# A change to a kernel

A Trainium2 kernel in raw Bass. Each change is traced through the code before it is run; then its result is given, and at the end why.

## The inputs

From the reference program:

~~~python
kernel_name = 'mk_vit_tower_cls_d2_tok_img768_r4_572872'
~~~

The reference program's inputs, by name, type and shape:

~~~text
x: float32 [32, 3, 112, 112]
cls_tok: float32 [1, 1, 192]
L0_tok_W: float32 [192, 768]
L0_attn_V_w: float32 [16, 192]
L0_attn_U_w: float32 [192, 16]
L0_attn_E1_w: float32 [64, 192]
L0_attn_E1_b: float32 [64]
L0_attn_E2_w: float32 [3, 64]
L0_attn_E2_b: float32 [3]
L0_attn_a_base: float32 [192]
L0_attn_a_delta: float32 [192]
L0_attn_C_w: float32 [192, 192]
L0_attn_G_w: float32 [192, 192]
L0_attn_G_b: float32 [192]
L0_ffn_Wg: float32 [192, 8]
L0_ffn_W1: float32 [8, 192, 768]
L0_ffn_b1: float32 [8, 768]
L0_ffn_W2: float32 [8, 768, 192]
L0_ffn_b2: float32 [8, 192]
L1_attn_Wqr: float32 [192, 192]
L1_attn_Wqi: float32 [192, 192]
L1_attn_Wkr: float32 [192, 192]
L1_attn_Wki: float32 [192, 192]
L1_attn_Wv: float32 [192, 192]
L1_ffn_enc_w: float32 [192, 64]
L1_ffn_enc_b: float32 [64]
L1_ffn_sw_w: float32 [64, 8]
L1_ffn_sw_b: float32 [8]
L1_ffn_w1: float32 [8, 192, 64]
L1_ffn_b1: float32 [8, 64]
L1_ffn_w2: float32 [8, 64, 192]
L1_ffn_b2: float32 [8, 192]
~~~

## The kernel

This version passes the check below. Parts that the changes do not touch are left out, as marked.

~~~python
from contextlib import ExitStack
import concourse.bass as bass
from concourse import mybir
ALU = mybir.AluOpType
ACT = mybir.ActivationFunctionType
AX = mybir.AxisListType
F32 = mybir.dt.float32
I32 = mybir.dt.int32
P = 128
B, T, D = 32, 50, 192
FG = 96
HALF = 64
CB = 8
CT = CB * T
CW = CB * HALF
TILES = CB // 2
CHUNKS = B // CB
NT = B // 2
KC = 6
E = 8
# ... lines 21 to 23 left out
HEADS, DH = 12, 16
HG = 3
EPS = 1e-5
HW = 2 * T
VW = DH + 1
SCALE2 = 1.0 / DH
SLOTS = 14 * P
MOE_TILES = 2 * B * T // P + E - 1
# ... lines 32 to 36 left out
def build(nc, A, out):
    with ExitStack() as ctx:
        here = [SBUF_START]
        def sb(name, shape, dt=F32):
            size = 4
            for n in shape[1:]:
                size *= n
            t = nc.alloc_sbuf_tensor_at(name, shape, dt, offset=here[0])
            here[0] += -(-size // 32) * 32
            return t
        def sem(name):
            return ctx.enter_context(nc.semaphore(name))
# ... lines 49 to 52 left out
        ps = ctx.enter_context(nc.psum_tensor("ps", [P, 8, 512], F32))
# ... lines 54 to 71 left out
        ident = sb("ident", [P, P])
        neg_half = sb("neg_half", [P, TILES])
        eps = sb("eps", [P, TILES])
        to_kk = sb("to_kk", [P, P])
        def two(name, shape, dt=F32):
            return [sb(f"{name}{u}", shape, dt) for u in range(2)]
        stats = two("stats", [P, TILES, 6])
        meanvar = two("meanvar", [P, TILES, 2])
        rstd = two("rstd", [P, TILES])
        carrier = two("carrier", [P, 9])
        pool_carrier = two("pool_carrier", [P, 3])
# ... lines 83 to 94 left out
        valid = sb("valid", [P, 1])
        skip = sb("skip", [P, 1])
        region = sb("region", [P, E])
        next_row = sb("next_row", [P, E])
# ... lines 99 to 103 left out
        rank = two("rank", [P, TILES, E])
        others = two("others", [P, TILES, E])
        chosen = two("chosen", [P, TILES, E])
        before = two("before", [P, TILES + 1, E])
        row_of = two("row_of", [P, TILES, E])
        row_sum = two("row_sum", [P, 2, TILES])
        rows = two("rows", [P, 2, TILES], I32)
        all_first = sb("all_first", [P, NT, E])
        all_second = sb("all_second", [P, NT, E])
# ... lines 113 to 121 stand in the diff
        ones_e = sb("ones_e", [P, E])
        tiles_to = sb("tiles_to", [P, E])
        tile_expert = sb("tile_expert", [P, MOE_TILES + 2])
# ... lines 125 to 168 left out
        vals = two("vals", [P, CB, HEADS // 2, 2, VW])
        xeT = two("xeT", [R1 + 1, CW])
        assert here[0] <= experts_at
        sc = two("sc", [P, TILES * HEADS, HALF])
        kk = two("kk", [P, HG, CB, 2, T])
        y_first = two("y_first", [P, TILES, D])
        y_second = two("y_second", [P, TILES, D])
        squares = two("squares", [P, HEADS, 2, T])
        sc_max = two("sc_max", [P, TILES * HEADS])
        probsT = two("probsT", [P, HEADS // 2, P])
        inv_sum = two("inv_sum", [P, HEADS])
        ctx_tok = two("ctx_tok", [P, TILES, D])
# ... lines 181 to 191 left out
        ys_dram = nc.dram_tensor("ys_dram", (MOE_TILES * P, D), F32, kind="Internal").ap()
# ... lines 193 to 204 left out
        route_step = sem("route_step")
        chosen_done = sem("chosen_done")
# ... lines 207 to 216 stand in the diff
        tails_zero = sem("tails_zero")
        table_step = sem("table_step")
# ... lines 219 to 234 left out
        ys_done = sem("ys_done")
# ... lines 236 to 242 stand in the diff
        logits_in_psum = sem("logits_in_psum")
# ... lines 244 to 255 left out
        kk_act_done = sem("kk_act_done")
        kk_dve_done = sem("kk_dve_done")
        scores_in_psum = sem("scores_in_psum")
        squares_done = sem("squares_done")
        sc2_done = sem("sc2_done")
        sc2_max_done = sem("sc2_max_done")
# ... lines 262 to 264 left out
        exp_done = sem("exp_done")
        pT_in_psum = sem("pT_in_psum")
        pT_act_done = sem("pT_act_done")
        pT_dve_done = sem("pT_dve_done")
        ctx_in_psum = sem("ctx_in_psum")
        inv_sum_done = sem("inv_sum_done")
        ctx_scaled = sem("ctx_scaled")
# ... lines 272 to 290 left out
        out_ready = sem("out_ready")
# ... lines 292 to 305 left out
        gated_done = sem("gated_done")
# ... lines 307 to 313 stand in the diff
            return bass.AP(ap.tensor, ap.offset, [list(ap.ap[0]), [0, n], *map(list, ap.ap[1:])])
        def count(cc, u):
            return 2 * cc + u + 1
        def chunk_of(buf, cc, u):
            return buf[:, bass.ds((2 * cc + u) * TILES, TILES), :]
        def tile_of(buf, cc, u, i):
            return buf[:, bass.ds((2 * cc + u) * TILES + i, 1), :].rearrange("p i d -> p (i d)")
        def spread(ap, n):
            return bass.AP(ap.tensor, ap.offset, [*map(list, ap.ap), [0, n]])
# ... lines 323 to 336 left out
        def tokv(slot, width=D):
# ... lines 338 to 340 left out
        with nc.Block() as block:
            @block.sync
            def _(sp):
# ... lines 344 to 361 left out
                sp.dma_start(xs_dram[NULL_ROW:NULL_ROW + P, :], zeros[:, :]).then_inc(null_zero, 16)
                sp.wait_ge(patch_done, CHUNKS)
                for dst, src in late_loads:
                    sp.dma_start(dst, src).then_inc(late_in, 16)
                sp.wait_ge(off_done, 1)
# ... lines 367 to 377 stand in the diff
                    row = sp.value_load(load_row_int[0:1, v:v + 1], min_val=0, max_val=ROWS - P)
                    sp.dma_start(xs[v][:, :], xs_dram[bass.ds(row, P), :]).then_inc(xs_in, 16)
                with sp.Fori(0, MOE_TILES // 2) as tt:
# ... lines 381 to 388 left out
                sp.wait_ge(xs_in, 16 * (MOE_TILES + 2))
                for c in range(CHUNKS):
                    sp.wait_ge(out_ready, c + 1)
                    for half in range(2):
# ... lines 393 to 399 stand in the diff
                nc.gpsimd.memset(eps[:, :], EPS)
                nc.gpsimd.memset(ident[:, :], 0.0).then_inc(ident_zero, 1)
# ... lines 402 to 420 left out
                def inverse_deviation(norm, u, n):
                    pool.wait_ge(var_done[norm], n)
                    nc.gpsimd.tensor_tensor(rstd[u][:, :], meanvar[u][:, :, 1], eps[:, :],
                                            ALU.add).then_inc(eps_added[norm], 1)
                    pool.wait_ge(eps_added[norm], n)
                    nc.gpsimd.tensor_tensor(rstd[u][:, :], rstd[u][:, :], neg_half[:, :],
                                            ALU.pow).then_inc(rstd_done[norm], 1)
                with pool.Fori(0, CHUNKS // 2) as cc:
# ... lines 429 to 431 left out
                    for u in range(2):
                        pool.wait_ge(rows_done, count(cc, u))
                        nc.gpsimd.tensor_tensor(pool_carrier[u][:, 0:1], eps[:, 0:1], eps[:, 0:1], ALU.add)
                        for i in range(TILES):
                            for k in range(2):
                                nc.gpsimd.indirect_dma_start(
                                    out=xs_dram[:, :], out_offset=bass.IndirectOffsetOnAxis(ap=rows[u][:, k, i:i + 1], axis=0),
                                    in_=x2_tok[u][:, i, :], in_offset=None, bounds_check=ROWS - 1,
                                    oob_is_err=False).then_inc(scattered[u], 16)
                    for u in range(2):
                        pool.wait_ge(scattered[u], MOVES * cc + MOVES)
                        nc.gpsimd.tensor_tensor(pool_carrier[u][:, 2:3], eps[:, 0:1], eps[:, 0:1],
                                                ALU.add).then_inc(x2_moved, 1)
                pool.wait_ge(x2_moved, MOVED0 + CHUNKS)
                pool.wait_ge(table_done, 1)
                for u in range(2):
# ... lines 448 to 468 stand in the diff
                pe.wait_ge(ident_done, 1)
                def turn(norm, u, banks, n):
                    pe.wait_ge(x_done[norm], n)
# ... lines 472 to 478 left out
                with pe.Fori(0, CHUNKS // 2) as cc:
                    X = [0, 4]
                    Y = [2, 6]
                    for u in range(2):
                        pe.wait_ge(patches_in[u], 16 * cc + 16)
                        for i in range(TILES):
                            dst = tokv(X[u])[:, i // 2, i % 2, :]
# ... lines 486 to 588 left out
                pe.wait_ge(late_const, 1)
# ... lines 590 to 598 stand in the diff
                        for j in range(HG):
# ... lines 600 to 617 left out
                    for u in range(2):
                        pe.wait_ge(q_done, 3 * (2 * cc + u) + 3)
                        pe.wait_ge(k_done, 3 * (2 * cc + u) + 3)
                        for j in range(HG):
                            if j == 2:
                                pe.wait_ge(v_low_done, count(cc, u))
# ... lines 624 to 676 stand in the diff
                        mm.then_inc(enc_in_psum, 1)
# ... lines 678 to 707 left out
            def _(act):
# ... lines 709 to 756 left out
                with act.Fori(0, MOE_TILES // 2) as tt:
# ... lines 758 to 762 left out
                    for v in range(2):
                        act.wait_ge(hidT_in_psum, HIDT0 + 2 * tt + v + 1)
                        act.wait_ge(ys_in_psum, YSP0 + 2 * tt + v - 1)
                        nc.scalar.copy(hidT[v][:, 0:3, :], ps[:, 4 + 2 * v, 0:3 * P].rearrange("p (m t) -> p m t", m=3)
                                       ).then_inc(hidT_act_done, 1)
                    for v in range(2):
# ... lines 769 to 775 stand in the diff
                        for j in range(HG):
                            act.wait_ge(q_in_psum, 3 * (2 * cc + u) + j + 1)
                            nc.scalar.copy(seqs(q[u][:, j, :]), packed(ps[:, W[u] + (2, 0, 2)[j], 0:CT])).then_inc(q_done, 1)
                        act.wait_ge(v_in_psum, count(cc, u))
                        for bank in range(2):
                            last = nc.scalar.copy(
                                vals[u][0:HALF, 4 * bank:4 * bank + 4, :, 0, 0:DH],
                                ps[0:HALF, W[u] + bank, 0:4 * FG].rearrange("p (s h d) -> p s h d", s=4, d=DH))
                        last.then_inc(v_low_done, 1)
                    for u in range(2):
# ... lines 786 to 813 stand in the diff
                        act.wait_ge(enc_in_psum, count(cc, u))
                        nc.scalar.activation(seqs(xeT[u][0:R1, :]), packed(ps[0:R1, W[u] + 2, 0:CT]), ACT.Identity,
# ... lines 816 to 828 left out
            def _(dve):
# ... lines 830 to 856 left out
                for u in range(2):
                    nc.vector.memset(lam[u][:, :, :], 0.0)
                    nc.vector.memset(zT[u][:, :], 0.0)
# ... lines 860 to 866 stand in the diff
                nc.vector.tensor_scalar(half_e2_b[:, :], e2_b[:, :], 0.5, None, ALU.mult).then_inc(lam_coef_done, 1)
                dve.wait_ge(tanh_done, 1)
                nc.vector.tensor_scalar(lam_scale[:, :], tanh_delta[:, :], 0.25, None, ALU.mult).then_inc(lam_coef_done, 1)
# ... lines 870 to 872 left out
                nc.vector.tensor_scalar(lam_bias[:, :], lam_mid[:, :], 0.5, None, ALU.mult).then_inc(lam_coef_done, 1)
                def norm_stats(norm, u, src, n):
                    for i in range(TILES):
# ... lines 876 to 882 stand in the diff
                def norm_apply(norm, u, src, n):
                    dve.wait_ge(rstd_done[norm], n)
                    for i in range(TILES):
                        last = nc.vector.tensor_scalar((x2_tok if norm == 1 else x_tok)[u][:, i, :], src(i), meanvar[u][:, i, 0:1],
                                                       rstd[u][:, i:i + 1], ALU.subtract, ALU.mult)
                    last.then_inc(x_done[norm], 1)
                with dve.Fori(0, CHUNKS // 2) as cc:
# ... lines 890 to 920 left out
                    for u in range(2):
                        dve.wait_ge(h_done, count(cc, u))
                        nc.vector.tensor_copy(carrier[u][:, 4:5], gelu_y[u][:, 0, 0:1])
                        norm_stats(1, u, lambda i: tile_of(h, cc, u, i), count(cc, u))
# ... lines 925 to 930 stand in the diff
                        k = ROUTE_STEPS * (2 * cc + u)
                        dve.wait_ge(logits_in_psum, n)
                        nc.vector.tensor_reduce(r_max[u][:, :], got, AX.X, ALU.max).then_inc(route_step, 1)
# ... lines 934 to 939 left out
                        nc.vector.reciprocal(r_sum[u][:, :], r_sum[u][:, :]).then_inc(route_step, 1)
                        dve.wait_ge(route_step, k + 3)
                        nc.vector.tensor_tensor(probs[u][:, :, :], r_exp[u][:, :, :], spread(r_sum[u][:, :], E),
# ... lines 943 to 948 stand in the diff
                            nc.vector.tensor_scalar(chunk_of(all_gates, cc, u)[:, :, gate], best[u][:, :], 1.0, None,
                                                    ALU.mult)
# ... lines 951 to 969 left out
                        nc.vector.tensor_scalar(chosen[u][:, :, :], chosen[u][:, :, :], valid[:, 0:1], None,
                                                ALU.mult).then_inc(route_step, 1)
                        for i in range(TILES):
                            dve.wait_ge(route_step, k + 16 + i)
                            nc.vector.tensor_tensor(before[u][:, i + 1, :], before[u][:, i, :], chosen[u][:, i, :],
# ... lines 975 to 1002 stand in the diff
                    steps[0] += 1
                    ins.then_inc(table_step, 1)
                    dve.wait_ge(table_step, steps[0])
                dve.wait_ge(rows_done, CHUNKS)
# ... lines 1007 to 1027 left out
                for v in range(2):
                    last = nc.vector.memset(xsT[v][FG:FG + 1, :, :], 1.0)
                last.then_inc(xsT_ones, 1)
                nc.vector.memset(s_w1[FG:FG + E, 1, :], -OFF).then_inc(off_done, 1)
                linked(nc.vector.tensor_tensor(moved[:, :], tiles_to[:, :], n_tiles[:, :], ALU.subtract))
                linked(nc.vector.scalar_tensor_tensor(moved[:, :], moved[:, :], float(P), region[:, :], ALU.mult, ALU.subtract))
# ... lines 1034 to 1040 stand in the diff
                        dve.wait_ge(hid_in_psum, 2 * (2 * tt + v) + 2)
                        dve.wait_ge(hidT_in_psum, HIDT0 + 2 * tt + v - 1)
# ... lines 1043 to 1049 left out
                    for v in range(2):
                        e = dve.value_load(tile_expert_int[0:1, bass.ds(2 * tt + v, 1)], min_val=0, max_val=E - 1)
                        dve.wait_ge(ys_stored, 32 * tt + 16)
                        dve.wait_ge(ys_in_psum, YSP0 + 2 * tt + v + 1)
                        nc.vector.tensor_tensor(ys[v][:, :], ps[:, 2 * v + 1, 0:D],
                                                b2[:, bass.ds(e, 1), :].rearrange("p e d -> p (e d)"),
                                                ALU.add).then_inc(ys_done, 1)
# ... lines 1057 to 1066 stand in the diff
                    nc.vector.memset(xeT[u][R1:R1 + 1, :], 1.0)
                    nc.vector.memset(sc[u][:, :, T:HALF], 0.0)
# ... lines 1069 to 1097 stand in the diff
                            nc.vector.tensor_copy(kk[u][:, j, :, 0, :], packed(ps[:, W[u] + (3, 1, 3)[j], 0:CT])).then_inc(k_done, 1)
                        dve.wait_ge(v_in_psum, count(cc, u))
                        for bank in range(2):
                            last = nc.vector.tensor_copy(
                                vals[u][HALF:P, 4 * bank:4 * bank + 4, :, 1, 0:DH],
                                ps[HALF:P, W[u] + bank, 0:4 * FG].rearrange("p (s h d) -> p s h d", s=4, d=DH))
                        last.then_inc(v_high_done, 1)
# ... lines 1105 to 1154 stand in the diff
                        dve.wait_ge(s_logits_in_psum, n)
                        nc.vector.tensor_reduce(s_max[u][:, :], got, AX.X, ALU.max).then_inc(s_max_done, 1)
# ... lines 1157 to 1159 left out
                    for u in range(2):
# ... lines 1161 to 1166 left out
                        nc.vector.tensor_reduce(s_best[u][:, :], s_rank[u][:, :, :], AX.X, ALU.max).then_inc(s_best_done, 1)
                        dve.wait_ge(s_best_done, n)
                        nc.vector.tensor_tensor(s_onehot[u][:, :, :], s_rank[u][:, :, :], spread(s_best[u][:, :], E),
# ... lines 1170 to 1180 stand in the diff
                                tile_of(h, cc, u, i), ALU.mult, ALU.add)
                        last.then_inc(out_ready, 1)
# ... lines 1183 to 1246 left out
~~~

## The check

Each version is built for the chip and then run in the instruction-level simulator with its race detector on. The run must end, and the outputs must be finite and agree with the reference within bounds. A version can fail by a data race, a semaphore race, a deadlock, NaN or inf, wrong values, a read of memory that it has not written, or a refusal by the build. The simulator fills memory that was never written with NaN and refuses most reads of bytes that still belong to an earlier tile.

## Change 1, to the kernel above

~~~diff
--- before.py
+++ after.py
@@ -113,9 +113,9 @@
         all_rows = sb("all_rows", [P, 2, NT])
         row_move = sb("row_move", [P, 2, NT])
         moved = sb("moved", [P, E])
+        y_sum = sb("y_sum", [P, 2, NT])
         y_rows = sb("y_rows", [P, 2, NT], I32)
         all_gates = sb("all_gates", [P, NT, 2])
-        rows_now = two("rows_now", [P, 2, TILES], I32)
         counts = sb("counts", [P, E])
         steps128 = sb("steps128", [P, 13])
         n_tiles = sb("n_tiles", [P, E])
@@ -207,10 +207,10 @@
         ranks_in_psum = sem("ranks_in_psum")
         rows_done = sem("rows_done")
         off_done = sem("off_done")
+        y_rows_done = sem("y_rows_done")
         ramp_copied = sem("ramp_copied")
         row_step = sem("row_step")
         xsT_ones = sem("xsT_ones")
-        y_init = sem("y_init")
         scattered = [sem("scattered0"), sem("scattered1")]
         x2_moved = sem("x2_moved")
         null_zero = sem("null_zero")
@@ -236,7 +236,6 @@
         ys_stored = sem("ys_stored")
         vals_zero = sem("vals_zero")
         gathered = [sem("gathered0"), sem("gathered1")]
-        rows_now_done = sem("rows_now_done")
         first_added = sem("first_added")
         moe_added = sem("moe_added")
         route_bias = sem("route_bias")
@@ -307,7 +306,8 @@
         h_done = sem("h_done")
         tanh_done = sem("tanh_done")
         out_done = sem("out_done")
-        MOVED0, STORED0, OUT0, YS0, HIDT0, YSP0 = 2, 16, 16, 2, 2, 2
+        PAIRS = CHUNKS // 2
+        MOVED0, STORED0, YS0, HIDT0, YSP0 = 2, 16, 2, 2, 2
         MOVES = 2 * TILES * 16
         ROUTE_STEPS, ROW_STEPS = 21, 5
         def repeat(ap, n):
@@ -367,11 +367,11 @@
                 for e in range(E):
                     sp.dma_start(s_w1[FG + e:FG + e + 1, 1, R1 * e:R1 * e + R1], A["s_b1"][e:e + 1, :]).then_inc(late_in, 16)
                 sp.wait_ge(table_done, 1)
-                sp.wait_ge(x2_moved, MOVED0 + CHUNKS)
                 for e in range(E):
                     row = sp.value_load(next_row_int[0:1, e:e + 1], min_val=0, max_val=NULL_ROW - P)
                     sp.dma_start(xs_dram[bass.ds(row, P), :], zeros[:, :]).then_inc(tails_zero, 16)
                 sp.wait_ge(tails_zero, 16 * E)
+                sp.wait_ge(x2_moved, MOVED0 + CHUNKS)
                 sp.wait_ge(null_zero, 16)
                 sp.wait_ge(late_in, LATE)
                 for v in range(2):
@@ -393,7 +393,7 @@
                         sp.dma_start(
                             out[CT * c:CT * c + CT, :].rearrange("(i two t) d -> two t i d", two=2, t=T)[half],
                             out_tok[c % 2][HALF * half:HALF * half + T, :, :]).then_inc(out_done, 16)
-                sp.wait_ge(out_done, OUT0 + 32 * CHUNKS)
+                sp.wait_ge(out_done, 32 * CHUNKS)
             @block.gpsimd
             def _(pool):
                 nc.gpsimd.memset(neg_half[:, :], -0.5)
@@ -448,21 +448,30 @@
                     nc.gpsimd.memset(q[u][:, :, :], 0.0)
                     last = nc.gpsimd.memset(vals[u][:, :, :, :, :], 0.0)
                 last.then_inc(vals_zero, 1)
+                def fetch(pair, u, k):
+                    for i in range(TILES):
+                        t = (2 * pair + u) * TILES + i
+                        nc.gpsimd.indirect_dma_start(
+                            out=(y_first, y_second)[k][u][:, i, :], out_offset=None, in_=ys_dram[:, :],
+                            in_offset=bass.IndirectOffsetOnAxis(ap=y_rows[:, k, t:t + 1], axis=0),
+                            bounds_check=MOE_TILES * P - 1, oob_is_err=False).then_inc(gathered[u], 16)
+                pool.wait_ge(y_rows_done, 1)
                 pool.wait_ge(ys_stored, STORED0 + 16 * MOE_TILES)
-                pool.wait_ge(y_init, 1)
-                with pool.Fori(0, CHUNKS // 2) as cc:
-                    for u in range(2):
-                        pool.wait_ge(rows_now_done, count(cc, u))
-                        nc.gpsimd.tensor_tensor(pool_carrier[u][:, 1:2], eps[:, 0:1], eps[:, 0:1], ALU.add)
-                        for k, dst in enumerate((y_first, y_second)):
-                            for i in range(TILES):
-                                nc.gpsimd.indirect_dma_start(
-                                    out=dst[u][:, i, :], out_offset=None, in_=ys_dram[:, :],
-                                    in_offset=bass.IndirectOffsetOnAxis(ap=rows_now[u][:, k, i:i + 1], axis=0),
-                                    bounds_check=MOE_TILES * P - 1, oob_is_err=False).then_inc(gathered[u], 16)
-                    for norm in (2, 3):
+                fetch(0, 0, 0)
+                fetch(0, 0, 1)
+                fetch(0, 1, 0)
+                for pair in range(PAIRS):
+                    inverse_deviation(2, 0, count(pair, 0))
+                    if pair == 0:
+                        fetch(0, 1, 1)
+                    inverse_deviation(2, 1, count(pair, 1))
+                    if pair < PAIRS - 1:
                         for u in range(2):
-                            inverse_deviation(norm, u, count(cc, u))
+                            pool.wait_ge(moe_added, count(pair, u))
+                            fetch(pair + 1, u, 0)
+                            fetch(pair + 1, u, 1)
+                    for u in range(2):
+                        inverse_deviation(3, u, count(pair, u))
             @block.tensor
             def _(pe):
                 pe.wait_ge(const_done, 1)
@@ -590,9 +599,11 @@
                 pe.wait_ge(late_in, LATE)
                 pe.wait_ge(xsT_done, MOE_TILES + 2)
                 pe.wait_ge(ys_done, YS0 + MOE_TILES)
-                with pe.Fori(0, CHUNKS // 2) as cc:
-                    W = [0, 4]
-                    for u in range(2):
+                W = [0, 4]
+                for cc in range(PAIRS):
+                    for u in range(2):
+                        if cc:
+                            pe.wait_ge(out_ready, count(cc - 1, u))
                         turn(2, u, W[u], count(cc, u))
                     for u in range(2):
                         pe.wait_ge(xT_done[2], count(cc, u))
@@ -624,53 +635,54 @@
                                 pe.wait_ge(v_high_done, count(cc, u))
                             mm = pe.matmul(ps[:, W[u] + (2, 3, 0)[j], 0:CT], to_kk[:, :], kk[u][:, j, :, 0, :],
                                            start=True, stop=True).then_inc(kk_in_psum, 1)
-                    for i in range(TILES):
-                        for u in range(2):
-                            if i == 0:
-                                pe.wait_ge(kk_act_done, 2 * (2 * cc + u) + 2)
-                                pe.wait_ge(kk_dve_done, count(cc, u))
-                            else:
-                                pe.wait_ge(squares_done, 8 * cc + 2 * i + u - 1)
+                    for t in range(2 * TILES):
+                        u, i = divmod(t, TILES)
+                        if t < 2:
+                            pe.wait_ge(kk_act_done, 2 * count(cc, t))
+                            pe.wait_ge(kk_dve_done, count(cc, t))
+                        else:
+                            pe.wait_ge(squares_done, 8 * cc + t - 1)
+                        for b in range(2):
                             for j in range(HG):
                                 for r in range(4):
-                                    for b in range(2):
-                                        mm = pe.matmul(ps[HALF * b:HALF * b + HALF, W[u] + r, HW * j:HW * j + HW],
-                                                       q[u][32 * r:32 * r + 32, j, P * i + HALF * b:P * i + HALF * b + HALF],
-                                                       kk[u][32 * r:32 * r + 32, j, 2 * i + b, :, :],
-                                                       start=True, stop=True)
-                            mm.then_inc(scores_in_psum, 1)
-                    for i in range(TILES + 1):
-                        for u in range(2):
-                            t = 8 * cc + 2 * i + u
-                            if i < TILES:
-                                if i == 0:
-                                    pe.wait_ge(exp_done, count(cc, u))
-                                    pe.wait_ge(squares_done, 8 * cc + 7 + u)
-                                else:
-                                    pe.wait_ge(pT_act_done, t - 1)
-                                    pe.wait_ge(pT_dve_done, t - 1)
+                                    mm = pe.matmul(ps[HALF * b:HALF * b + HALF, W[t % 2] + r, HW * j:HW * j + HW],
+                                                   q[u][32 * r:32 * r + 32, j, P * i + HALF * b:P * i + HALF * b + HALF],
+                                                   kk[u][32 * r:32 * r + 32, j, 2 * i + b, :, :],
+                                                   start=True, stop=True)
+                        mm.then_inc(scores_in_psum, 1)
+                    for t in range(2 * TILES + 1):
+                        if t < 2 * TILES:
+                            u, i = divmod(t, TILES)
+                            if i == 0:
+                                pe.wait_ge(exp_done, count(cc, u))
+                            if t < 2:
+                                pe.wait_ge(squares_done, 8 * cc + 7 + t)
+                            else:
+                                pe.wait_ge(pT_act_done, 8 * cc + t - 1)
+                                pe.wait_ge(pT_dve_done, 8 * cc + t - 1)
+                            for pr in range(HEADS // 2):
+                                h0 = HEADS * i + 2 * pr
+                                mm = pe.transpose(ps[:, W[t % 2] + pr // 3, P * (pr % 3):P * (pr % 3) + P],
+                                                  sc[u][:, h0:h0 + 2, :].rearrange("p h k -> p (h k)"), ident[:, :])
+                            mm.then_inc(pT_in_psum, 1)
+                        if t >= 1:
+                            u, i = divmod(t - 1, TILES)
+                            slot = (t - 1) % 2
+                            pe.wait_ge(pT_act_done, 8 * cc + t)
+                            pe.wait_ge(pT_dve_done, 8 * cc + t)
+                            if t >= 3:
+                                pe.wait_ge(ctx_scaled, 8 * cc + t - 2)
+                            for b in range(2):
                                 for pr in range(HEADS // 2):
-                                    h0 = HEADS * i + 2 * pr
-                                    mm = pe.transpose(ps[:, W[u] + pr // 3, P * (pr % 3):P * (pr % 3) + P],
-                                                      sc[u][:, h0:h0 + 2, :].rearrange("p h k -> p (h k)"), ident[:, :])
-                                mm.then_inc(pT_in_psum, 1)
-                            if i >= 1:
-                                pe.wait_ge(pT_act_done, t - 1)
-                                pe.wait_ge(pT_dve_done, t - 1)
-                                if i >= 3:
-                                    pe.wait_ge(ctx_scaled, t - 5)
-                                for b in range(2):
-                                    for pr in range(HEADS // 2):
-                                        mm = pe.matmul(ps[HALF * b:HALF * b + HALF, W[u] + 2 + i % 2,
-                                                          2 * VW * pr:2 * VW * pr + 2 * VW],
-                                                       probsT[u][:, pr, HALF * b:HALF * b + HALF],
-                                                       vals[u][:, 2 * (i - 1) + b, pr, :, :], start=True, stop=True)
-                                mm.then_inc(ctx_in_psum, 1)
+                                    mm = pe.matmul(ps[HALF * b:HALF * b + HALF, W[slot] + 2, 2 * VW * pr:2 * VW * pr + 2 * VW],
+                                                   probsT[slot][:, pr, HALF * b:HALF * b + HALF],
+                                                   vals[u][:, 2 * i + b, pr, :, :], start=True, stop=True)
+                            mm.then_inc(ctx_in_psum, 1)
                     for u in range(2):
                         turn(3, u, W[u], count(cc, u))
                     for u in range(2):
                         pe.wait_ge(xT_done[3], count(cc, u))
-                        pe.wait_ge(ctx_scaled, 8 * cc + 8)
+                        pe.wait_ge(ctx_scaled, 8 * cc + 7 + u)
                         for g in range(2):
                             mm = pe.matmul(ps[0:R1, W[u] + 2, 0:CT], enc_w[:, g, :], seqs(xT[u][0:FG, g, :]),
                                            start=(g == 0), stop=(g == 1))
@@ -769,7 +781,7 @@
                         rows_turned(v, 2 * tt + v + 3)
                 act.wait_ge(late_const, 1)
                 W = [0, 4]
-                with act.Fori(0, CHUNKS // 2) as cc:
+                for cc in range(PAIRS):
                     for u in range(2):
                         turned(2, u, W[u], count(cc, u))
                     for u in range(2):
@@ -786,28 +798,39 @@
                         for n, j in enumerate((0, 2)):
                             act.wait_ge(kk_in_psum, 3 * (2 * cc + u) + j + 1)
                             nc.scalar.copy(kk[u][:, j, :, 1, :], packed(ps[:, W[u] + (2, 3, 0)[j], 0:CT])).then_inc(kk_act_done, 1)
-                    for i in range(TILES):
-                        for u in range(2):
-                            act.wait_ge(scores_in_psum, 8 * cc + 2 * i + u + 1)
-                            if i:
-                                act.wait_ge(sc2_done, 8 * cc + 2 * i + u - 1)
-                            nc.scalar.activation(squares[u][:, :, :, :].rearrange("p (r j) c k -> p r (j c k)", r=4),
-                                                 ps[:, W[u]:W[u] + 4, 0:HG * HW], ACT.Square).then_inc(squares_done, 1)
-                    for u in range(2):
-                        act.wait_ge(sc2_max_done, 8 * cc + 7 + u)
+                    def square(t):
+                        act.wait_ge(scores_in_psum, 8 * cc + t + 1)
+                        if t >= 2:
+                            act.wait_ge(sc2_done, 8 * cc + t - 1)
+                        nc.scalar.activation(squares[t % 2][:, :, :, :].rearrange("p (r j) c k -> p r (j c k)", r=4),
+                                             ps[:, W[t % 2]:W[t % 2] + 4, 0:HG * HW], ACT.Square).then_inc(squares_done, 1)
+                    def root(u):
+                        act.wait_ge(sc2_max_done, 8 * cc + 4 * u + 4)
                         nc.scalar.activation(sc[u][:, :, 0:T], sc[u][:, :, 0:T], ACT.Sqrt,
                                              scale=SCALE2).then_inc(sqrt_done, 1)
                         nc.scalar.activation(sc_max[u][:, :], sc_max[u][:, :], ACT.Sqrt,
                                              scale=SCALE2).then_inc(sqrt_max_done, 1)
-                    for u in range(2):
+                    def weights(u):
                         act.wait_ge(sc_shifted, count(cc, u))
                         nc.scalar.activation(sc[u][:, :, 0:T], sc[u][:, :, 0:T], ACT.Exp).then_inc(exp_done, 1)
-                    for i in range(TILES):
-                        for u in range(2):
-                            act.wait_ge(pT_in_psum, 8 * cc + 2 * i + u + 1)
-                            if i:
-                                act.wait_ge(ctx_in_psum, 8 * cc + 2 * i + u - 1)
-                            nc.scalar.copy(probsT[u][:, 0:3, :], ps[:, W[u], 0:3 * P]).then_inc(pT_act_done, 1)
+                    def turned_weights(t):
+                        act.wait_ge(pT_in_psum, 8 * cc + t + 1)
+                        if t >= 2:
+                            act.wait_ge(ctx_in_psum, 8 * cc + t - 1)
+                        nc.scalar.copy(probsT[t % 2][:, 0:3, :], ps[:, W[t % 2], 0:3 * P]).then_inc(pT_act_done, 1)
+                    for t in range(6):
+                        square(t)
+                    root(0)
+                    square(6)
+                    weights(0)
+                    square(7)
+                    turned_weights(0)
+                    root(1)
+                    turned_weights(1)
+                    turned_weights(2)
+                    weights(1)
+                    for t in range(3, 2 * TILES):
+                        turned_weights(t)
                     for u in range(2):
                         turned(3, u, W[u], count(cc, u))
                     for u in range(2):
@@ -860,7 +883,7 @@
                     nc.vector.memset(xT[u][0:FG, :, :], 0.0)
                     last = nc.vector.memset(xT[u][FG:FG + 1, :, :], 1.0)
                 last.then_inc(const_done, 1)
-                for started, at in ((x2_moved, MOVED0), (ys_stored, STORED0), (out_done, OUT0), (ys_done, YS0),
+                for started, at in ((x2_moved, MOVED0), (ys_stored, STORED0), (ys_done, YS0),
                                     (hidT_in_psum, HIDT0), (ys_in_psum, YSP0)):
                     dve.sem_inc(started, at)
                 dve.wait_ge(load, LOADED)
@@ -876,7 +899,8 @@
                         last = nc.vector.bn_stats(stats[u][:, i, :], src(i))
                     last.then_inc(stats_done[norm], 1)
                     dve.wait_ge(stats_done[norm], n)
-                    nc.vector.tensor_copy(carrier[u][:, norm:norm + 1], stats[u][:, 0, 0:1])
+                    if not isinstance(n, int):
+                        nc.vector.tensor_copy(carrier[u][:, norm:norm + 1], stats[u][:, 0, 0:1])
                     for i in range(TILES):
                         last = nc.vector.bn_aggr(meanvar[u][:, i, :], stats[u][:, i, :])
                     last.then_inc(var_done[norm], 1)
@@ -925,6 +949,28 @@
                     for u in range(2):
                         dve.wait_ge(x2_moved, MOVED0 + 2 * cc + u - 1)
                         norm_apply(1, u, lambda i: tile_of(h, cc, u, i), count(cc, u))
+                    def rows_of(u):
+                        n = count(cc, u)
+                        k = ROW_STEPS * (2 * cc + u)
+                        got = ps[:, Y[u], 64:64 + TILES * E].rearrange("p (i e) -> p i e", e=E)
+                        dve.wait_ge(ranks_in_psum, n)
+                        nc.vector.tensor_tensor(row_of[u][:, :, :], got, repeat(next_row[:, :], TILES),
+                                                ALU.add).then_inc(row_step, 1)
+                        dve.wait_ge(row_step, k + 1)
+                        nc.vector.tensor_tensor(next_row[:, :], ps[:, Y[u], 64 + TILES * E:64 + (TILES + 1) * E],
+                                                next_row[:, :], ALU.add).then_inc(row_step, 1)
+                        nc.vector.tensor_tensor(rank[u][:, :, :], chunk_of(all_first, cc, u), row_of[u][:, :, :],
+                                                ALU.mult).then_inc(row_step, 1)
+                        nc.vector.tensor_tensor(others[u][:, :, :], chunk_of(all_second, cc, u), row_of[u][:, :, :],
+                                                ALU.mult).then_inc(row_step, 1)
+                        dve.wait_ge(row_step, k + 4)
+                        nc.vector.tensor_reduce(row_sum[u][:, 0, :], rank[u][:, :, :], AX.X, ALU.add)
+                        nc.vector.tensor_reduce(row_sum[u][:, 1, :], others[u][:, :, :], AX.X, ALU.add).then_inc(row_step, 1)
+                        dve.wait_ge(row_step, k + 5)
+                        nc.vector.tensor_scalar(rows[u][:, :, :], row_sum[u][:, :, :], valid[:, 0:1], skip[:, 0:1],
+                                                ALU.mult, ALU.add)
+                        nc.vector.tensor_scalar(all_rows[:, :, bass.ds((2 * cc + u) * TILES, TILES)], row_sum[u][:, :, :],
+                                                valid[:, 0:1], skip[:, 0:1], ALU.mult, ALU.add).then_inc(rows_done, 1)
                     for u in range(2):
                         n = count(cc, u)
                         got = ps[:, Y[u], 0:TILES * E].rearrange("p (i e) -> p i e", e=E)
@@ -943,6 +989,8 @@
                                                 ALU.mult).then_inc(route_step, 1)
                         dve.wait_ge(route_step, k + 4)
                         first, second = chunk_of(all_first, cc, u), chunk_of(all_second, cc, u)
+                        if u == 1:
+                            rows_of(0)
                         for src, dst, gate, at in ((probs, first, 0, 4), (others, second, 1, 9)):
                             nc.vector.tensor_reduce(best[u][:, :], src[u][:, :, :], AX.X, ALU.max).then_inc(route_step, 1)
                             dve.wait_ge(route_step, k + at + 1)
@@ -975,28 +1023,7 @@
                                                     ALU.add).then_inc(route_step, 1)
                         dve.wait_ge(route_step, k + 16 + TILES)
                         nc.vector.tensor_copy(carrier[u][:, 6:7], before[u][:, TILES, 0:1]).then_inc(chosen_done, 1)
-                    for u in range(2):
-                        n = count(cc, u)
-                        k = ROW_STEPS * (2 * cc + u)
-                        got = ps[:, Y[u], 64:64 + TILES * E].rearrange("p (i e) -> p i e", e=E)
-                        dve.wait_ge(ranks_in_psum, n)
-                        nc.vector.tensor_tensor(row_of[u][:, :, :], got, repeat(next_row[:, :], TILES),
-                                                ALU.add).then_inc(row_step, 1)
-                        dve.wait_ge(row_step, k + 1)
-                        nc.vector.tensor_tensor(next_row[:, :], ps[:, Y[u], 64 + TILES * E:64 + (TILES + 1) * E],
-                                                next_row[:, :], ALU.add).then_inc(row_step, 1)
-                        nc.vector.tensor_tensor(rank[u][:, :, :], chunk_of(all_first, cc, u), row_of[u][:, :, :],
-                                                ALU.mult).then_inc(row_step, 1)
-                        nc.vector.tensor_tensor(others[u][:, :, :], chunk_of(all_second, cc, u), row_of[u][:, :, :],
-                                                ALU.mult).then_inc(row_step, 1)
-                        dve.wait_ge(row_step, k + 4)
-                        nc.vector.tensor_reduce(row_sum[u][:, 0, :], rank[u][:, :, :], AX.X, ALU.add)
-                        nc.vector.tensor_reduce(row_sum[u][:, 1, :], others[u][:, :, :], AX.X, ALU.add).then_inc(row_step, 1)
-                        dve.wait_ge(row_step, k + 5)
-                        nc.vector.tensor_scalar(rows[u][:, :, :], row_sum[u][:, :, :], valid[:, 0:1], skip[:, 0:1],
-                                                ALU.mult, ALU.add)
-                        nc.vector.tensor_scalar(all_rows[:, :, bass.ds((2 * cc + u) * TILES, TILES)], row_sum[u][:, :, :],
-                                                valid[:, 0:1], skip[:, 0:1], ALU.mult, ALU.add).then_inc(rows_done, 1)
+                    rows_of(1)
                 N = MOE_TILES + 2
                 steps = [0]
                 def linked(ins):
@@ -1034,7 +1061,8 @@
                 for k, onehot in enumerate((all_first, all_second)):
                     linked(nc.vector.tensor_tensor(onehot[:, :, :], onehot[:, :, :], repeat(moved[:, :], NT), ALU.mult))
                     linked(nc.vector.tensor_reduce(row_move[:, k, :], onehot[:, :, :], AX.X, ALU.add))
-                linked(nc.vector.tensor_tensor(y_rows[:, :, :], all_rows[:, :, :], row_move[:, :, :], ALU.add))
+                linked(nc.vector.tensor_tensor(y_sum[:, :, :], all_rows[:, :, :], row_move[:, :, :], ALU.add))
+                nc.vector.tensor_scalar(y_rows[:, :, :], y_sum[:, :, :], valid[:, 0:1], None, ALU.mult).then_inc(y_rows_done, 1)
                 dve.wait_ge(table_done, 1)
                 with dve.Fori(0, MOE_TILES // 2) as tt:
                     for v in range(2):
@@ -1057,10 +1085,6 @@
                 dve.wait_ge(ys_in_psum, YSP0 + MOE_TILES)
                 dve.wait_ge(vals_zero, 1)
                 for u in range(2):
-                    nc.vector.memset(y_first[u][:, :, :], 0.0)
-                    last = nc.vector.memset(y_second[u][:, :, :], 0.0)
-                last.then_inc(y_init, 1)
-                for u in range(2):
                     nc.vector.memset(vals[u][0:HALF, :, :, 0, DH:VW], 1.0)
                     nc.vector.memset(vals[u][HALF:P, :, :, 1, DH:VW], 1.0)
                     nc.vector.memset(xeT[u][0:R1, :], 0.0)
@@ -1069,29 +1093,23 @@
                     last = nc.vector.memset(s_hidT[u][:, :, :].rearrange("p m (s t) -> p (m s) t", t=HALF)[:, :, T:HALF], 0.0)
                 last.then_inc(late_const, 1)
                 W = [0, 4]
-                with dve.Fori(0, CHUNKS // 2) as cc:
-                    for u in range(2):
-                        nc.vector.tensor_copy(rows_now[u][:, :, :], y_rows[:, :, bass.ds((2 * cc + u) * TILES, TILES)]).then_inc(rows_now_done, 1)
-                    for u in range(2):
-                        dve.wait_ge(gathered[u], MOVES * cc + MOVES)
-                        nc.vector.tensor_copy(carrier[u][:, 7:8], y_second[u][:, 0, 0:1])
+                def add_experts(pair, u):
+                    dve.wait_ge(gathered[u], MOVES * pair + MOVES)
+                    for out_of, gate, added in ((y_first, 0, first_added), (y_second, 1, moe_added)):
                         for i in range(TILES):
                             last = nc.vector.scalar_tensor_tensor(
-                                tile_of(h, cc, u, i), y_first[u][:, i, :], tile_of(all_gates, cc, u, i)[:, 0:1],
-                                tile_of(h, cc, u, i), ALU.mult, ALU.add)
-                        last.then_inc(first_added, 1)
-                        dve.wait_ge(first_added, count(cc, u))
-                        for i in range(TILES):
-                            last = nc.vector.scalar_tensor_tensor(
-                                tile_of(h, cc, u, i), y_second[u][:, i, :], tile_of(all_gates, cc, u, i)[:, 1:2],
-                                tile_of(h, cc, u, i), ALU.mult, ALU.add)
-                        last.then_inc(moe_added, 1)
-                    for u in range(2):
-                        dve.wait_ge(moe_added, count(cc, u))
-                        nc.vector.tensor_copy(carrier[u][:, 8:9], y_second[u][:, 0, 0:1])
-                        norm_stats(2, u, lambda i: tile_of(h, cc, u, i), count(cc, u))
-                    for u in range(2):
-                        norm_apply(2, u, lambda i: tile_of(h, cc, u, i), count(cc, u))
+                                tile_of(h, pair, u, i), out_of[u][:, i, :], tile_of(all_gates, pair, u, i)[:, gate:gate + 1],
+                                tile_of(h, pair, u, i), ALU.mult, ALU.add)
+                        last.then_inc(added, 1)
+                        dve.wait_ge(added, count(pair, u))
+                    norm_stats(2, u, lambda i: tile_of(h, pair, u, i), count(pair, u))
+                def start(pair):
+                    add_experts(pair, 0)
+                    norm_apply(2, 0, lambda i: tile_of(h, pair, 0, i), count(pair, 0))
+                    add_experts(pair, 1)
+                    norm_apply(2, 1, lambda i: tile_of(h, pair, 1, i), count(pair, 1))
+                start(0)
+                for cc in range(PAIRS):
                     for u in range(2):
                         for j in range(HG):
                             dve.wait_ge(k_in_psum, 3 * (2 * cc + u) + j + 1)
@@ -1105,50 +1123,61 @@
                     for u in range(2):
                         dve.wait_ge(kk_in_psum, 3 * (2 * cc + u) + 2)
                         nc.vector.tensor_copy(kk[u][:, 1, :, 1, :], packed(ps[:, W[u] + 3, 0:CT])).then_inc(kk_dve_done, 1)
-                    for i in range(TILES):
-                        for u in range(2):
-                            n = 8 * cc + 2 * i + u + 1
-                            dst = sc[u][:, HEADS * i:HEADS * i + HEADS, 0:T]
-                            dve.wait_ge(squares_done, n)
-                            nc.vector.tensor_tensor(dst, squares[u][:, :, 0, :], squares[u][:, :, 1, :],
-                                                    ALU.add).then_inc(sc2_done, 1)
-                            dve.wait_ge(sc2_done, n)
-                            nc.vector.tensor_reduce(sc_max[u][:, HEADS * i:HEADS * i + HEADS], dst, AX.X,
-                                                    ALU.max).then_inc(sc2_max_done, 1)
-                    for u in range(2):
+                    def add_squares(t):
+                        u, i = divmod(t, TILES)
+                        dst = sc[u][:, HEADS * i:HEADS * i + HEADS, 0:T]
+                        dve.wait_ge(squares_done, 8 * cc + t + 1)
+                        nc.vector.tensor_tensor(dst, squares[t % 2][:, :, 0, :], squares[t % 2][:, :, 1, :],
+                                                ALU.add).then_inc(sc2_done, 1)
+                        dve.wait_ge(sc2_done, 8 * cc + t + 1)
+                        nc.vector.tensor_reduce(sc_max[u][:, HEADS * i:HEADS * i + HEADS], dst, AX.X,
+                                                ALU.max).then_inc(sc2_max_done, 1)
+                    def shift(u):
                         dve.wait_ge(sqrt_done, count(cc, u))
                         dve.wait_ge(sqrt_max_done, count(cc, u))
                         nc.vector.tensor_tensor(sc[u][:, :, 0:T], sc[u][:, :, 0:T], spread(sc_max[u][:, :], T),
                                                 ALU.subtract).then_inc(sc_shifted, 1)
-                    for i in range(TILES + 1):
-                        for u in range(2):
-                            if i < TILES:
-                                dve.wait_ge(pT_in_psum, 8 * cc + 2 * i + u + 1)
-                                if i:
-                                    dve.wait_ge(ctx_in_psum, 8 * cc + 2 * i + u - 1)
-                                nc.vector.tensor_copy(probsT[u][:, 3:6, :], ps[:, W[u] + 1, 0:3 * P]).then_inc(pT_dve_done, 1)
-                            if i >= 1:
-                                n = 8 * cc + 2 * (i - 1) + u + 1
-                                got = ps[:, W[u] + 2 + i % 2, 0:HEADS * VW].rearrange("p (r j d) -> p r j d", r=4, d=VW)
-                                dve.wait_ge(ctx_in_psum, n)
-                                nc.vector.reciprocal(inv_sum[u][:, :].rearrange("p (r j) -> p r j", r=4),
-                                                     got[:, :, :, DH]).then_inc(inv_sum_done, 1)
-                                dve.wait_ge(inv_sum_done, n)
-                                nc.vector.tensor_tensor(
-                                    ctx_tok[u][:, i - 1, :].rearrange("p (j r d) -> p r j d", j=HG, r=4),
-                                    got[:, :, :, 0:DH],
-                                    spread(inv_sum[u][:, :].rearrange("p (r j) -> p r j", r=4), DH),
-                                    ALU.mult).then_inc(ctx_scaled, 1)
-                    for u in range(2):
-                        dve.wait_ge(ctx_scaled, 8 * cc + 7 + u)
+                    def turned_weights(t):
+                        dve.wait_ge(pT_in_psum, 8 * cc + t + 1)
+                        if t >= 2:
+                            dve.wait_ge(ctx_in_psum, 8 * cc + t - 1)
+                        nc.vector.tensor_copy(probsT[t % 2][:, 3:6, :], ps[:, W[t % 2] + 1, 0:3 * P]).then_inc(pT_dve_done, 1)
+                    def context(t):
+                        u, i = divmod(t, TILES)
+                        got = ps[:, W[t % 2] + 2, 0:HEADS * VW].rearrange("p (r j d) -> p r j d", r=4, d=VW)
+                        dve.wait_ge(ctx_in_psum, 8 * cc + t + 1)
+                        nc.vector.reciprocal(inv_sum[t % 2][:, :].rearrange("p (r j) -> p r j", r=4),
+                                             got[:, :, :, DH]).then_inc(inv_sum_done, 1)
+                        dve.wait_ge(inv_sum_done, 8 * cc + t + 1)
+                        nc.vector.tensor_tensor(
+                            ctx_tok[u][:, i, :].rearrange("p (j r d) -> p r j d", j=HG, r=4), got[:, :, :, 0:DH],
+                            spread(inv_sum[t % 2][:, :].rearrange("p (r j) -> p r j", r=4), DH),
+                            ALU.mult).then_inc(ctx_scaled, 1)
+                    def attend(u):
+                        dve.wait_ge(ctx_scaled, 8 * cc + 4 * u + 4)
                         nc.vector.tensor_tensor(chunk_of(h, cc, u), chunk_of(h, cc, u), ctx_tok[u][:, :, :],
                                                 ALU.add).then_inc(attended, 1)
-                    for u in range(2):
                         dve.wait_ge(attended, count(cc, u))
-                        nc.vector.tensor_copy(carrier[u][:, 5:6], ctx_tok[u][:, 0, 0:1])
                         norm_stats(3, u, lambda i: tile_of(h, cc, u, i), count(cc, u))
-                    for u in range(2):
-                        norm_apply(3, u, lambda i: tile_of(h, cc, u, i), count(cc, u))
+                    for t in range(6):
+                        add_squares(t)
+                    shift(0)
+                    add_squares(6)
+                    add_squares(7)
+                    turned_weights(0)
+                    turned_weights(1)
+                    context(0)
+                    shift(1)
+                    for t in range(2, 2 * TILES + 1):
+                        if t < 2 * TILES:
+                            turned_weights(t)
+                        context(t - 1)
+                        if t == TILES + 1:
+                            attend(0)
+                        elif t == TILES + 3:
+                            norm_apply(3, 0, lambda i: tile_of(h, cc, 0, i), count(cc, 0))
+                    attend(1)
+                    norm_apply(3, 1, lambda i: tile_of(h, cc, 1, i), count(cc, 1))
                     for u in range(2):
                         n = count(cc, u)
                         got = ps[:, W[u] + 3, 0:TILES * E].rearrange("p (i e) -> p i e", e=E)
@@ -1170,11 +1199,14 @@
                                                 ALU.is_equal).then_inc(onehot_done, 1)
                         dve.wait_ge(s_sum_done, n)
                         nc.vector.reciprocal(s_prob[u][:, :], s_sum[u][:, :]).then_inc(s_prob_done, 1)
+                    if cc < PAIRS - 1:
+                        start(cc + 1)
                     for u in range(2):
                         n = count(cc, u)
                         dve.wait_ge(s_out_in_psum, n)
                         dve.wait_ge(s_prob_done, n)
-                        dve.wait_ge(out_done, OUT0 + 64 * cc)
+                        if cc:
+                            dve.wait_ge(out_done, 32 * count(cc - 1, u))
                         for i in range(TILES):
                             last = nc.vector.scalar_tensor_tensor(
                                 out_tok[u][:, i, :], tokv(W[u])[:, i // 2, i % 2, :], s_prob[u][:, i:i + 1],
~~~

### Trace

1. Hunks in order, no judgement yet.
 - `y_sum` (128 B per partition) is added and `rows_now` (two of 32 B) goes.
 - `y_rows_done` is added; `y_init` and `rows_now_done` go; `OUT0` goes and `PAIRS` = 2 appears.
 - SP: the zeroing of expert tails moves ahead of the `x2_moved` wait; the final `out_done` wait becomes 32*CHUNKS.
 - Pool: gathers go through `fetch`, prefetching the next pair.
 - PE, ACT, DVE: the last phase is unrolled over `PAIRS`; scores, transposes and contexts are numbered t = 0..7 with PSUM slot `W[t % 2]`, and `squares`, `probsT` and `inv_sum` follow t % 2.
 - PE: `turn(2, ...)` waits on `out_ready`; the `enc_w` matmul waits on `ctx_scaled`.
 - DVE: `rows_of(0)` moves into routing of u = 1; `y_rows` comes from `y_sum` times `valid`; `start(cc + 1)` precedes the output; the `out_done` wait becomes per u.

2. Who writes the new offsets? `linked(...)` writes `y_sum` and waits on it, then one DVE `tensor_scalar` writes int32 `y_rows` and increments `y_rows_done`; Pool waits for 1. Multiplying by `valid` sends idle partitions to row 0, which is in range and stored, since Pool also waits `ys_stored` for 16 + 16*MOE_TILES. Every row of `y_first` and `y_second` is thus gathered, so the removed memsets leave no NaN. That full wait also follows the expert phase that the `y_init` path followed. Space grows by 64 B.

3. Can tail zeroing race with the scatter? `table_done` comes after `rows_done` reaches CHUNKS, so `next_row` is final, while scatters may still move. Region e has 14*128 = 1792 rows; at most 1600 tokens pick one expert, and 1600 + 128 = 1728. The zeros start past the last scattered row and stay in the region. Addresses are disjoint, and the loads still wait on both `tails_zero` and `x2_moved`. A detector that charged a scatter with the whole of `xs_dram` would object; nothing printed says it does.

4. `rows_of(0)` early: it needs `ranks_in_psum` n = 2cc+1, which follows `chosen_done` of u = 0, already incremented. By then `logits_in_psum` of u = 1 has been met, so PE is not held before it. `row_step` targets are still 5*(2cc+u)+1..5 in the order u = 0, 1. `rows[0]` was protected by the earlier `x2_moved` waits. The PE rank lines are left out.

5. Gathers: `MOVES` = 2*4*16 = 128. Pair 0: `gathered[0]` reaches 128 from `fetch(0,0,0)` and `fetch(0,0,1)`. `fetch(0,1,1)` follows `inverse_deviation(2, 0, 1)`, which needs only `gathered[0]`, so no cycle. Pair 1's fetch overwrites `y_first[u]` after `moe_added` 1 or 2, incremented after the last read; it also follows DVE's wait for 128, so the 256 target admits only new increments. This pair closes.

6. Scores, cc = 0: t = 0 writes banks 0..3 after the `kk` copies of u = 0 (`kk_act_done` 2, `kk_dve_done` 1); t = 1 writes 4..7 after 4 and 2. t = 2 waits `squares_done` 1, t = 7 waits 6: each frees its slot. `square(t)` waits `sc2_done` t-1, the add of t-2, so `squares[t % 2]` is free. For cc = 1 all gain 8.

7. Is there a cycle between ACT and DVE? ACT runs squares 0..5, then `root(0)` at `sc2_max_done` 4. DVE adds 0..5, then `shift(0)` waits that root. ACT does `square(6)`, `weights(0)`, `square(7)`; DVE adds 6 and 7. PE transposes t = 0 after `exp_done` 1 and `squares_done` 7. `root(1)` has its 8 maxima. DVE `context(0)` needs ctx 0, which PE issues after transposes of t = 1; ACT supplies `turned_weights(0)` and (1). Then `shift(1)`, `weights(1)`, and t = 4 transposes at `exp_done` 2. No cycle.

8. Context banks are 2 and 6. Ctx 2, issued at t = 3, waits `ctx_scaled` 1, the reader of bank 2. `probsT[t % 2]` is rewritten after ctx t-2. The encoder's bank 2 waits `ctx_scaled` 7 (context 6), bank 6 waits 8. All closed.

9. Norms: `stats`, `meanvar` and `rstd` of u are reused in DVE order with waits on Pool between. `start(1)` writes `x_tok` after `s_logits_in_psum` for both u, hence after `turn(3, ...)` read it. PE's `turn(2, ...)` of pair 1 waits `out_ready` 1 and 2, after the output has read those banks. `out_ready` does not depend on pair 1 transposes, so no deadlock.

10. Output buffer: for cc = 1, u = 0, DVE waits `32 * count(0, 0)` = 32 before writing `out_tok[0]`. Which increments reach 32? SP, on `out_ready` 1, issues two DMAs from `out_tok[0]`, 16 each; on `out_ready` 2 two from `out_tok[1]`, 16 each, on the same `out_done`. SP has no `out_done` wait between them; its only one is the final 32*CHUNKS = 128. DVE raised both `out_ready` values in cc = 0, so all four may be in flight, total 64.

11. Does issue order make 32 mean chunk 0? The Trainium skill's "DMA: Bandwidth & Descriptors" says completion is not FIFO per issuing engine, and that two DMAs in flight sharing a semaphore can let a wait pass before the earlier one landed. Chunk 1's two DMAs, or a mix of partial increments, can meet 32 while chunk 0's still read `out_tok[0]`. At the u = 0 wait the old target of 16 + 64*cc took every issued increment. For u = 1 the target 64 takes all four and is sound. Nothing else between DVE and chunk 0's store orders them: `start(1)` waits only on gathers, Pool and DVE's own increments, and `s_out_in_psum` on PE.

12. Weighing: one fault remains, an ambiguous wait at cc = 1, u = 0, with the overwrite of `out_tok[0]` as its data consequence. The wait itself is what different increments can meet, so a semaphore race is the likely first report. Doubt remains if the detector treats one SP queue as ordered. Values would likely be right in a timed run, since much work lies between.

Verdict before the run: it fails with a semaphore race (chance of passing: 34 in 100).

### Result

The version failed with a semaphore race.

~~~text
SemaphoreRace: DVE (I-3901) waits for semaphore $243 out_done >= 32, which can be met by SP (I-516) (incremented it to 16), SP (I-517) (incremented it to 32) and also by SP (I-519) (incremented it to 48), SP (I-520) (incremented it to 64): on hardware the wait may pass after either.
~~~

## Trying a fix

Steps 10 and 11 found this fault. DVE I-3901 is the wait for 32 before `out_tok[0]` is rewritten; SP I-516 and I-517 are chunk 0's stores, I-519 and I-520 chunk 1's. Each buffer needs its own semaphore.

~~~diff
--- before.py
+++ after.py
@@ -306,5 +306,5 @@
         h_done = sem("h_done")
         tanh_done = sem("tanh_done")
-        out_done = sem("out_done")
+        out_done = [sem("out_done0"), sem("out_done1")]
         PAIRS = CHUNKS // 2
         MOVED0, STORED0, YS0, HIDT0, YSP0 = 2, 16, 2, 2, 2
@@ -393,6 +393,7 @@
                         sp.dma_start(
                             out[CT * c:CT * c + CT, :].rearrange("(i two t) d -> two t i d", two=2, t=T)[half],
-                            out_tok[c % 2][HALF * half:HALF * half + T, :, :]).then_inc(out_done, 16)
-                sp.wait_ge(out_done, 32 * CHUNKS)
+                            out_tok[c % 2][HALF * half:HALF * half + T, :, :]).then_inc(out_done[c % 2], 16)
+                for u in range(2):
+                    sp.wait_ge(out_done[u], 32 * PAIRS)
             @block.gpsimd
             def _(pool):
@@ -1207,5 +1208,5 @@
                         dve.wait_ge(s_prob_done, n)
                         if cc:
-                            dve.wait_ge(out_done, 32 * count(cc - 1, u))
+                            dve.wait_ge(out_done[u], 32 * cc)
                         for i in range(TILES):
                             last = nc.vector.scalar_tensor_tensor(
~~~

With `cc` = 1 each wait for 32 can be met only by both stores from its own `out_tok[u]`; the next increments need `out_ready`, raised after that wait. The final targets of 64 each cover all 8 stores. One semaphore is added while the change frees more than it adds. The remaining risk is a race that this message hid, or a left-out use of `out_done`; both look unlikely from the trace. Chance of passing: 84 in 100.

The patched version passed the check.

The run confirms the patch in this check; it was not run on a chip. It cures the fault and keeps the per-buffer wait, giving up no overlap. "Each buffer needs its own semaphore" is too strong: on one semaphore, a target that counts all four stores of pair 0 would do, but ties `out_tok[0]` to chunk 1's stores. "The final targets of 64 each cover all 8 stores" is loose: each covers four.

## Why change 1 failed

The Trainium skill's DMA page gives the rule: completion is not FIFO per issuing engine, and DMAs in flight on one semaphore can let a wait pass early. Before the change, `OUT0 + 64 * cc` protected these lines: 80, the 16 that DVE added plus all 64 issued by then.

By that page a chip is exposed too: a store is spread over several DMA engines, and chunk 1's increments from engines that run ahead can fill the count while an engine that lags still reads `out_tok[0]` for chunk 0, as DVE overwrites it. No chip run shows the corruption (not run).

The trace in hindsight. The forecast was right, and steps 10 and 11 decided it.

Step 9's "`stats`, `meanvar` and `rstd` of u are reused in DVE order with waits on Pool between" holds for the printed calls. Step 11's "For u = 1 the target 64 takes all four and is sound" is false for the failing version. By that wait DVE has raised `out_ready` to 3, so SP may have issued chunk 2's two stores as well, and their increments from engines that run ahead can complete the 64 while an engine that lags still reads `out_tok[1]` for chunk 1. Step 11 is also too wide in saying that chunk 1's two DMAs alone can meet 32 while chunk 0's still read. Both chunks' stores have one shape and one queue, so they use the same rings, and in one ring a later write, the increment included, comes after an earlier read. The danger is the mix of partial increments, which step 11 names as well. Step 12's count of one fault is short by this wait, which the message does not name. The patched version closes it too: chunks 0 and 2 count on `out_done[0]`, and `out_done[1]` reaches 32 only from chunk 1's two stores.

Step 6's "For cc = 1 all gain 8" is false for the `kk` waits: the `kk_act_done` targets gain 4 and the `kk_dve_done` targets gain 2. The `squares_done` and `sc2_done` targets do gain 8, and the conclusion of step 6 stands.

Step 4 rested on left-out PE rank lines, and step 3 left open whether the detector charges a scatter with all of `xs_dram`. Step 12 doubted whether one SP queue counts as ordered; the result settles that it does not for the increments that this wait can meet. The patched version differs only in the lines of `out_done` and passes, so the early zeroing, the early `rows_of(0)` and the prefetch raise no objection in this check.

To carry over. When a change narrows a wait on a semaphore shared by several DMAs, add up every increment that may arrive before the wait passes. A target below that total identifies the earlier transfers only if the increments it leaves out are ordered after the wait or after the increments it counts.
